# A change to a kernel

A Trainium2 kernel in Tile for eight cores. Each change is traced through the code before it is run; then its result is given, and at the end why.

## The inputs

From the reference program:

~~~python
kernel_name = 'mk_seq_preln_d1_jaxref_r4_c3c013'
~~~

The reference program's inputs, by name, type and shape, before any split over the cores:

~~~text
L0_attn_x: bfloat16 [4, 2048, 512]
L0_attn_time_maa_k: bfloat16 [1, 1, 512]
L0_attn_time_maa_v: bfloat16 [1, 1, 512]
L0_attn_time_maa_r: bfloat16 [1, 1, 512]
L0_attn_time_maa_g: bfloat16 [1, 1, 512]
L0_attn_time_decay: bfloat16 [32, 1]
L0_attn_time_faaaa: bfloat16 [32, 1]
L0_attn_Wr: bfloat16 [512, 512]
L0_attn_Wk: bfloat16 [512, 512]
L0_attn_Wv: bfloat16 [512, 512]
L0_attn_Wg: bfloat16 [512, 512]
L0_attn_Wo: bfloat16 [512, 512]
L0_attn_gamma: bfloat16 [512]
L0_attn_beta: bfloat16 [512]
L0_ffn_W0: bfloat16 [2048, 512]
L0_ffn_bias0: bfloat16 [2048]
L0_ffn_W1: bfloat16 [512, 2048]
L0_ffn_bias1: bfloat16 [512]
~~~

## The kernel

This version passes the check below.

~~~python
from concourse import mybir, bass
BF = mybir.dt.bfloat16
F32 = mybir.dt.float32
I32 = mybir.dt.int32
ALU = mybir.AluOpType
ACT = mybir.ActivationFunctionType
AX = mybir.AxisListType
P = 128
C = 512
NB = 4
NT = 8
H = 32
NF = 16
EPS_LN = 1e-5
EPS_GN = 1e-5 * 144
def input_shard_spec():
    return {}
def kernel(tc, ins, outs):
    nc = tc.nc
    ins = {k: v[tuple(slice(None) for _ in v.shape)] for k, v in ins.items()}
    outs = [o[tuple(slice(None) for _ in o.shape)] for o in outs]
    out = outs[0]
    V, S, G, PE = nc.vector, nc.scalar, nc.gpsimd, nc.tensor
    from contextlib import ExitStack
    with ExitStack() as es:
        sb = es.enter_context(tc.sbuf_pool(name="sb", bufs=1))
        wk = es.enter_context(tc.sbuf_pool(name="wk", bufs=2))
        ps = es.enter_context(tc.psum_pool(name="ps", bufs=1))
        dr = es.enter_context(tc.tile_pool(name="dr", bufs=1, space=bass.MemoryType.DRAM))
        es.enter_context(tc.manual_schedule(engines={mybir.EngineType.Pool}))
        es_early = ExitStack()
        ea = es_early.enter_context(tc.sbuf_pool(name="ea", bufs=1))
        tpb = ps.tile([P, 512], F32, name="tpb")
        half = [0]
        def pmm(name, tag="mm", dt=F32):
            if tag == "tp":
                half[0] ^= 1
                t = tpb[:, 256 * half[0]:256 * half[0] + 256]
                return t if dt == F32 else t.bitcast(dt)
            n = 512 * (1 if dt == F32 else 2)
            return ps.tile([P, n], dt, name=name, tag=tag, bufs={"mm": 3, "sc": 2, "y": 2}[tag])
        def x4(name):
            return ea.tile([P, NB, 512], BF, name=name, tag="x4", bufs=3)
        pid_s = nc.sync.partition_id()
        xf = ins["L0_attn_x"].flatten_outer_dims()
        x = sb.tile([P, NT, C], BF, name="x")
        xh = ea.tile([1, C], BF, name="xh")
        for q in range(4):
            src = xf[bass.ds(pid_s * 1024 + q * 256, 256), :].rearrange("(t p) c -> p t c", p=P)
            nc.sync.dma_start(x[:, 2 * q:2 * q + 2, :], src)
            if q == 0:
                nc.sync.dma_start(xh[:], xf[bass.ds((pid_s * 1024 + 8191) % 8192, 1), :])
        def wT_load(pool, name, nb_out, nb_in):
            t = pool.tile([P, nb_in, nb_out * P], BF, name="wT_" + name)
            nc.sync.dma_start_transpose(t[:], ins[name])
            return t
        td = ins["L0_attn_time_decay"].flatten()
        tdm = ea.tile([8, NB], BF, name="tdm")
        nc.gpsimd.dma_start(tdm[:], td.rearrange("(b h) -> h b", h=8))
        tdu = ea.tile([P, 2, H], BF, name="tdu")
        nc.gpsimd.dma_start(tdu[:, 0, :], td.partition_broadcast(P))
        nc.gpsimd.dma_start(tdu[:, 1, :], ins["L0_attn_time_faaaa"].flatten().partition_broadcast(P))
        vr = ea.tile([40, P], BF, name="vr")
        for i, n in enumerate(["time_maa_k", "time_maa_v", "time_maa_r", "time_maa_g"]):
            nc.scalar.dma_start(vr[4 * i:4 * i + 4, :], ins["L0_attn_" + n].flatten().rearrange("(b p) -> b p", p=P))
        wv_nat = x4("wv_nat")
        nc.scalar.dma_start(wv_nat[:], ins["L0_attn_Wv"].rearrange("(o p) c -> p o c", p=P))
        nc.gpsimd.dma_start(vr[16:20, :], ins["L0_attn_gamma"].rearrange("(b p) -> b p", p=P))
        nc.gpsimd.dma_start(vr[20:24, :], ins["L0_attn_beta"].rearrange("(b p) -> b p", p=P))
        nc.gpsimd.dma_start(vr[24:40, :], ins["L0_ffn_bias0"].rearrange("(b p) -> b p", p=P))
        b1bc = sb.tile([P, C], BF, name="b1bc")
        nc.gpsimd.dma_start(b1bc[:], ins["L0_ffn_bias1"].partition_broadcast(P))
        wkT = wT_load(ea, "L0_attn_Wk", 4, 4)
        wrT = wT_load(ea, "L0_attn_Wr", 4, 4)
        wgT = wT_load(ea, "L0_attn_Wg", 4, 4)
        woT = wT_load(sb, "L0_attn_Wo", 4, 4)
        w0T = wT_load(sb, "L0_ffn_W0", NF, 4)
        w1T = wT_load(sb, "L0_ffn_W1", 4, NF)
        ident = sb.tile([P, P], BF, name="ident")
        V.memset(ident[:], 1.0)
        G.affine_select(out=ident[:], in_=ident[:], pattern=[[1, P]], compare_op=ALU.is_equal, fill=0.0, base=0, channel_multiplier=-1)
        cen = ea.tile([P, P], BF, name="cen")
        blk = sb.tile([P, 8, 16], BF, name="blk")
        V.memset(blk[:], 1.0)
        G.affine_select(out=blk[:], in_=blk[:], pattern=[[-16, 8], [0, 16]], compare_op=ALU.is_ge, fill=0.0, base=0, channel_multiplier=1)
        G.affine_select(out=blk[:], in_=blk[:], pattern=[[16, 8], [0, 16]], compare_op=ALU.is_ge, fill=0.0, base=15, channel_multiplier=-1)
        V.scalar_tensor_tensor(cen[:], blk[:].rearrange("p a b -> p (a b)"), -1.0 / 16, ident[:], ALU.mult, ALU.add)
        sel = ea.tile([8, P], BF, name="sel")
        V.memset(sel[:], 1.0)
        G.affine_select(out=sel[:], in_=sel[:], pattern=[[1, P]], compare_op=ALU.is_ge, fill=0.0, base=0, channel_multiplier=-16)
        G.affine_select(out=sel[:], in_=sel[:], pattern=[[-1, P]], compare_op=ALU.is_ge, fill=0.0, base=15, channel_multiplier=16)
        par = sb.tile([P, 2], F32, name="par")
        V.tensor_reduce(par[:], blk[:, :, 0:1].rearrange("p (g two) o -> p two (g o)", two=2), AX.X, ALU.add)
        pid_v = nc.vector.partition_id()
        alt = ea.tile([P, 4, 2], F32, name="alt")
        V.memset(alt[:, :, 0:1], 0.0)
        V.memset(alt[:, :, 1:2], 1.0)
        hm = sb.tile([P, 1], F32, name="hm")
        V.tensor_copy(hm[:], alt[:].rearrange("p a b -> p (a b)")[:, bass.ds(pid_v, 1)])
        hmb = ea.tile([1, 1], BF, name="hmb")
        V.tensor_copy(hmb[:], hm[0:1, :])
        e63 = ea.tile([P, 1], F32, name="e63")
        c64 = ea.tile([P, 17], F32, name="c64")
        ci = ea.tile([P, 64], F32, name="ci")
        Et = ea.tile([P, 64], F32, name="Et")
        Mt = ea.tile([P, 64], BF, name="Mt")
        It = ea.tile([P, 64], BF, name="It")
        V.memset(Mt[:], 1.0)
        V.memset(It[:], 1.0)
        for q in range(2):
            r = slice(64 * q, 64 * q + 64)
            G.iota(e63[r, :], [[0, 1]], base=63, channel_multiplier=-1, allow_small_or_imprecise_dtypes=True)
            G.iota(Et[r, :], [[1, 64]], base=-1, channel_multiplier=-1, allow_small_or_imprecise_dtypes=True)
            G.affine_select(out=It[r, :], in_=It[r, :], pattern=[[1, 64]], compare_op=ALU.is_equal, fill=0.0, base=0, channel_multiplier=-1)
            G.affine_select(out=Mt[r, :], in_=Mt[r, :], pattern=[[1, 64]], compare_op=ALU.is_gt, fill=0.0, base=0, channel_multiplier=-1)
        G.iota(c64[:], [[64, 17]], base=0, channel_multiplier=0, allow_small_or_imprecise_dtypes=True)
        G.iota(ci[:], [[1, 64]], base=0, channel_multiplier=0, allow_small_or_imprecise_dtypes=True)
        v01 = sb.tile([P, NT, 16, 2, 32], BF, name="v01")
        def v01_pad(i):
            G.memset(v01[64:128, i, :, 0, :], 0.0)
            G.memset(v01[0:64, i, :, 1, :], 0.0)
        def rsqrt(o, var, n, scale, eps, tag):
            v = wk.tile([P, n], F32, name="rs_v" + tag, bufs=2)
            t = wk.tile([P, n], I32, name="rs_t" + tag, bufs=2)
            a = wk.tile([P, n], F32, name="rs_a" + tag, bufs=2)
            b = wk.tile([P, n], F32, name="rs_b" + tag, bufs=2)
            y = wk.tile([P, n], F32, name="rs_y" + tag, bufs=2)
            y2 = wk.tile([P, n], F32, name="rs_z" + tag, bufs=2)
            V.tensor_scalar(v[:], var, scale, eps, ALU.mult, ALU.add)
            V.tensor_scalar(t[:], v[:].bitcast(I32), 1, None, ALU.arith_shift_right)
            V.tensor_scalar(y[:].bitcast(I32), t[:], -1.0, 1597463007.0, ALU.mult, ALU.add)
            V.tensor_tensor(a[:], y[:], y[:], ALU.mult)
            V.scalar_tensor_tensor(b[:], a[:], -0.5, v[:], ALU.mult, ALU.mult)
            V.scalar_tensor_tensor(y2[:], b[:], 1.5, y[:], ALU.add, ALU.mult)
            V.tensor_tensor(a[:], y2[:], y2[:], ALU.mult)
            V.scalar_tensor_tensor(b[:], a[:], -0.5, v[:], ALU.mult, ALU.mult)
            V.scalar_tensor_tensor(o, b[:], 1.5, y2[:], ALU.add, ALU.mult)
        lwrow = ea.tile([P, H], F32, name="lwrow")
        S.activation(lwrow[:], tdu[:, 0, :], ACT.Exp)
        V.tensor_scalar(lwrow[:], lwrow[:], 1e30, -1.0, ALU.min, ALU.mult)
        lp = pmm("lp", "tp")
        PE.matmul(lp[:, 0:NB], sel[:], tdm[:], start=True, stop=True)
        lwP = ea.tile([P, NB], F32, name="lwP")
        S.activation(lwP[:], lp[:, 0:NB], ACT.Exp)
        V.tensor_scalar(lwP[:], lwP[:], 1e30, -1.0, ALU.min, ALU.mult)
        kwt = ea.tile([P, H, 16], BF, name="kwt")
        S.activation(kwt[:], lwrow[:].unsqueeze(2).to_broadcast([P, H, 16]), ACT.Exp, scale=e63[:])
        w64 = sb.tile([P, 17, NB], F32, name="w64")
        for b in range(NB):
            S.activation(w64[:, :, b], c64[:], ACT.Exp, scale=lwP[:, b:b + 1])
        rwt = sb.tile([P, NB, 64], BF, name="rwt")
        for b in range(NB):
            S.activation(rwt[:, b, :], ci[:], ACT.Exp, scale=lwP[:, b:b + 1])
        vt = pmm("vt", "tp", BF)
        PE.transpose(vt[:, 0:40], vr[:], ident[0:40, 0:40])
        vec = sb.tile([P, 40], F32, name="vec")
        V.tensor_copy(vec[:], vt[:, 0:40])
        def maa(i, b):
            return vec[:, 4 * i + b:4 * i + b + 1]
        wvT = ea.tile([P, NB, C], BF, name="wvT")
        def wv_centre():
            for b in range(NB):
                t = pmm("wvp")
                for o in range(4):
                    PE.matmul(t[:, o * P:(o + 1) * P], wv_nat[:, o, b * P:(b + 1) * P], cen[:], start=True, stop=True)
                S.copy(wvT[:, b, :], t[:])
        O = 8
        xT = ea.tile([P, NB, 1024 + O], BF, name="xT")
        dT = ea.tile([P, NB, 1024], BF, name="dT")
        mv = ea.tile([P, NT + 1, 2], F32, name="mv")
        rst = ea.tile([P, NT + 1], F32, name="rst")
        V.memset(mv[:, 0, :], 1.0)
        xnh = ea.tile([1, C], BF, name="xnh")
        kT = sb.tile([P, NB, 1024], BF, name="kT")
        Sall = ea.tile([P, 17, NB, 32], F32, name="Sall")
        V.memset(Sall[:, 0], 0.0)
        D = sb.tile([P, 4, 8, 64], BF, name="D")
        G.tensor_scalar(Et[:], Et[:], 0.0, None, ALU.max)
        xkvs, kvs = {}, {}
        def decay_table(g):
            lwg = lwrow[:].rearrange("p (b g q) -> p g b q", b=4, g=4, q=2)[:, g]
            ug = tdu[:, 1, :].rearrange("p (b g q) -> p g b q", b=4, g=4, q=2)[:, g]
            da = wk.tile([P, 4, 2, 64], F32, name="da", tag="f2k", bufs=2)
            Eb = Et[:].unsqueeze(1).unsqueeze(1).to_broadcast([P, 4, 2, 64])
            Mb = Mt[:].unsqueeze(1).to_broadcast([P, 8, 64])
            Ib = It[:].unsqueeze(1).unsqueeze(1).to_broadcast([P, 4, 2, 64])
            G.tensor_tensor(da[:], lwg.unsqueeze(3).to_broadcast([P, 4, 2, 64]), Eb, ALU.mult)
            dg = ea.tile([P, 8, 64], BF, name="dg")
            S.activation(dg[:], da[:].rearrange("p b q i -> p (b q) i"), ACT.Exp)
            V.tensor_tensor(dg[:], dg[:], Mb, ALU.mult)
            ud = ea.tile([P, 4, 2, 64], BF, name="ud")
            G.tensor_tensor(ud[:], ug.unsqueeze(3).to_broadcast([P, 4, 2, 64]), Ib, ALU.mult)
            V.tensor_tensor(D[:, g], dg[:], ud[:].rearrange("p b q i -> p (b q) i"), ALU.add)
        def ln1(q):
            lo, hi = q * 256, (q + 1) * 256
            if q == 0:
                sth = ea.tile([1, 6], F32, name="sth")
                V.bn_stats(sth[:], xh[:])
                V.bn_aggr(mv[0:1, 0, :], sth[:])
            for i in (2 * q, 2 * q + 1):
                st = wk.tile([P, 6], F32, name="st", bufs=4)
                V.bn_stats(st[:], x[:, i, :])
                V.bn_aggr(mv[:, 1 + i, :], st[:])
            c0 = 2 * q + (1 if q else 0)
            c1 = 2 * q + 3
            rsqrt(rst[:, c0:c1], mv[:, c0:c1, 1], c1 - c0, 1.0, EPS_LN, "l" if q else "h")
            tp = pmm("xtp", "y", BF)
            for j, i in enumerate((2 * q, 2 * q + 1)):
                xi = ea.tile([P, C], BF, name="xn", bufs=2)
                V.tensor_scalar(xi[:], x[:, i, :], mv[:, 1 + i, 0:1], rst[:, 1 + i:2 + i], ALU.subtract, ALU.mult)
                for b in range(NB):
                    PE.transpose(tp[:, b * 256 + j * P:b * 256 + (j + 1) * P], xi[:, b * P:(b + 1) * P], ident[:])
            if q == 0:
                V.tensor_scalar(xnh[:], xh[:], mv[0:1, 0, 0:1], rst[0:1, 0:1], ALU.subtract, ALU.mult)
                hp = pmm("hp", "tp")
                for b in range(NB):
                    PE.matmul(hp[:, b:b + 1], xnh[0:1, b * P:(b + 1) * P], hmb[0:1, 0:1], start=True, stop=True)
                V.tensor_copy(xT[:, :, O - 1:O], hp[:, 0:NB].unsqueeze(2))
            S.copy(xT[:, :, O + lo:O + hi], tp[:].rearrange("p (b t) -> p b t", b=NB))
            V.tensor_tensor(dT[:, :, lo:hi], xT[:, :, O + lo - 1:O + hi - 1], xT[:, :, O + lo:O + hi], ALU.subtract)
        def kv_mix(q):
            lo, hi = q * 256, (q + 1) * 256
            xkv = x4("xkv")
            xk, xv = xkv[:, :, 0:256], xkv[:, :, 256:512]
            for b in range(NB):
                V.tensor_scalar(xk[:, b, :], dT[:, b, lo:hi], maa(0, b), None, ALU.mult)
                S.activation(xv[:, b, :], dT[:, b, lo:hi], ACT.Copy, scale=maa(1, b))
            V.tensor_tensor(xk, xk, xT[:, :, O + lo:O + hi], ALU.add)
            G.tensor_tensor(xv, xv, xT[:, :, O + lo:O + hi], ALU.add)
            xkvs[q] = (xk, xv)
        def k_proj(q, m):
            lo, hi = q * 256, (q + 1) * 256
            t = pmm("kp")
            for mm in range(2):
                for b in range(NB):
                    PE.matmul(t[:, mm * 256:mm * 256 + 256], wkT[:, b, (m + mm) * P:(m + mm + 1) * P], xkvs[q][0][:, b, :], start=(b == 0), stop=(b == NB - 1))
            S.copy(kT[:, m:m + 2, lo:hi], t[:].rearrange("p (m t) -> p m t", m=2))
        def v_proj(q, j):
            i = 2 * q + j
            t = pmm("vp", "sc")
            for b in range(NB):
                PE.matmul(t[:], xkvs[q][1][:, b, j * P:(j + 1) * P], wvT[:, b, :], start=(b == 0), stop=(b == NB - 1))
            for c in range(2):
                r = slice(64 * c, 64 * c + 64)
                S.copy(v01[r, i, :, c, :], t[r, :].rearrange("p (a c) -> p a c", c=32))
        def kw_make(i):
            tk = pmm("tk", "tp", BF)
            for b in range(NB):
                PE.transpose(tk[:, b * P:(b + 1) * P], kT[:, b, i * P:(i + 1) * P], ident[:])
            kw = wk.tile([P, C], BF, name="kw", bufs=2)
            V.tensor_tensor(kw[:], tk[:, 0:C], kwt[:].rearrange("p h n -> p (h n)"), ALU.mult)
            kvs[i] = kw
        def kv_outer(i):
            kw = kvs[i]
            kv = pmm("kv", "tp")
            for p in range(16):
                b, g = p // 4, p % 4
                PE.matmul(kv[32 * g:32 * g + 32, b * 64:b * 64 + 64], kw[:, 32 * p:32 * p + 32],
                          v01[:, i, p].rearrange("p q c -> p (q c)"), start=True, stop=True,
                          tile_position=(0, 32 * g))
            kvv = kv[:, 0:256].rearrange("p (b q c) -> p q b c", b=4, q=2)
            for h in range(2):
                c = 2 * i + h
                V.tensor_tensor(Sall[:, c + 1], Sall[:, c], w64[:, 1, :].unsqueeze(2).to_broadcast([P, NB, 32]), ALU.mult)
                V.tensor_tensor(Sall[:, c + 1], Sall[:, c + 1], kvv[:, h], ALU.add)
        rT = sb.tile([P, NB, 1024], BF, name="rT")
        gT = sb.tile([P, NB, 1024], BF, name="gT")
        rg = {}
        def r_mix(hf):
            lo, hi = hf * 512, (hf + 1) * 512
            xr = x4("xr")
            for b in range(NB):
                V.tensor_scalar(xr[:, b, :], dT[:, b, lo:hi], maa(2, b), None, ALU.mult)
            V.tensor_tensor(xr[:], xr[:], xT[:, :, O + lo:O + hi], ALU.add)
            rg[0, hf] = xr
        def g_mix(hf):
            lo, hi = hf * 512, (hf + 1) * 512
            xg = x4("xg")
            for b in range(NB):
                S.activation(xg[:, b, :], dT[:, b, lo:hi], ACT.Copy, scale=maa(3, b))
                if hf == 0:
                    G.tensor_tensor(xg[:, b, :], xg[:, b, :], xT[:, b, O + lo:O + hi], ALU.add)
            if hf == 1:
                V.tensor_tensor(xg[:], xg[:], xT[:, :, O + lo:O + hi], ALU.add)
            rg[1, hf] = xg
        def r_proj(hf, m):
            lo, hi = hf * 512, (hf + 1) * 512
            t = pmm("rp")
            for b in range(NB):
                PE.matmul(t[:], wrT[:, b, m * P:(m + 1) * P], rg[0, hf][:, b, :], start=(b == 0), stop=(b == NB - 1))
            S.copy(rT[:, m, lo:hi], t[:])
        def g_proj(hf, m):
            lo, hi = hf * 512, (hf + 1) * 512
            t = pmm("gp")
            for b in range(NB):
                PE.matmul(t[:], wgT[:, b, m * P:(m + 1) * P], rg[1, hf][:, b, :], start=(b == 0), stop=(b == NB - 1))
            S.activation(gT[:, m, lo:hi], t[:], ACT.Silu)
        v01_pad(0)
        v01_pad(1)
        ln1(0)
        kv_mix(0)
        wv_centre()
        ln1(1)
        for q in range(4):
            if q < 3:
                v01_pad(2 * q + 2)
                v01_pad(2 * q + 3)
            k_proj(q, 0)
            if q < 3:
                kv_mix(q + 1)
            k_proj(q, 2)
            if q:
                kv_outer(2 * q - 2)
                kv_outer(2 * q - 1)
            if q < 2:
                ln1(q + 2)
            if q == 2:
                r_mix(0)
            v_proj(q, 0)
            v_proj(q, 1)
            kw_make(2 * q)
            kw_make(2 * q + 1)
            if q < 3:
                decay_table(q)
            else:
                g_mix(0)
        r_proj(0, 0)
        kv_outer(6)
        kv_outer(7)
        Sx = ea.tile([P, 9, NB * 32], BF, name="Sx")
        Sme = ea.tile([P, NB * 32], BF, name="Sme")
        V.tensor_copy(Sme[:], Sall[:, 16].rearrange("p b c -> p (b c)"))
        V.memset(Sx[:, 0], 0.0)
        decay_table(3)
        with tc.collective(replica_groups=[list(range(8))], shared_outs=[Sx[:]], sems=1) as cc:
            n = cc.remote_dma_broadcast_einops(Sx[:, 1:9, :], Sme[:], remote_sem=cc.sems[0], repeat="R p f -> S p R f")
            cc.wait_inc(cc.sems[0], n, acquire=[Sx[:]])
        r_proj(0, 1)
        r_proj(0, 2)
        r_proj(0, 3)
        Sin = ea.tile([P, NB, 32], F32, name="Sin")
        sc3 = sb.tile([P, 16, NB, 32], BF, name="sc3")
        def states(c, E):
            if c == 0:
                V.tensor_scalar(Sin[:].rearrange("p b c -> p (b c)"), Sx[:].rearrange("p r f -> p (r f)")[:, bass.ds(pid_v * 128, 128)], hm[:], None, ALU.mult)
            sc2 = wk.tile([P, 4, NB, 32], F32, name="sc2", tag="f2k", bufs=2)
            E.tensor_tensor(sc2[:], w64[:, c:c + 4, :].unsqueeze(3).to_broadcast([P, 4, NB, 32]),
                            Sin[:].unsqueeze(1).to_broadcast([P, 4, NB, 32]), ALU.mult)
            E.tensor_tensor(sc3[:, c:c + 4], sc2[:], Sall[:, c:c + 4], ALU.add)
        smask = blk[:].rearrange("p a b -> p (a b)").rearrange("p (g c) -> p g c", g=4)
        x1s, zTs = {}, {}
        def attn(i):
            ts = slice(i * P, (i + 1) * P)
            L = {}
            def prep():
                L["rAB"] = rAB = wk.tile([P, NB, 2, 2, 64], BF, name="rAB", bufs=2)
                rTi = rT[:, :, ts].rearrange("p b (q i) -> p b q i", q=2)
                for s in range(2):
                    S.activation(rAB[:, :, :, s, :], rTi, ACT.Copy, scale=par[:, s:s + 1])
                L["rw"] = rw = wk.tile([P, NB, 2, 64], BF, name="rw", bufs=2)
                V.tensor_tensor(rw[:], rTi, rwt[:].unsqueeze(2).to_broadcast([P, NB, 2, 64]), ALU.mult)
            def scores(g):
                t = pmm("scp", "sc")
                for q in range(2):
                    for b in range(NB):
                        c = 2 * i + q
                        PE.matmul(t[64 * q:64 * q + 64, b * 128:(b + 1) * 128], kT[32 * g:32 * g + 32, b, c * 64:c * 64 + 64],
                                  L["rAB"][32 * g:32 * g + 32, b, q].rearrange("p a i -> p (a i)"), start=True, stop=True,
                                  tile_position=(32 * g, 64 * q))
                L[g] = a = wk.tile([P, NB, 2, 64], BF, name="attm", bufs=5)
                V.tensor_tensor(a[:].rearrange("p b q i -> p (b q) i"), t[:].rearrange("p (h i) -> p h i", i=64), D[:, g], ALU.mult)
            def expand():
                L["sbd"] = sbd = wk.tile([P, 2, NB, 4, 32], BF, name="sbd", bufs=2)
                V.tensor_tensor(sbd[:].rearrange("p q b g c -> p (q b) g c"),
                                sc3[:, 2 * i:2 * i + 2].rearrange("p q b c -> p (q b) c").unsqueeze(2).to_broadcast([P, 8, 4, 32]),
                                smask.unsqueeze(1).to_broadcast([P, 8, 4, 32]), ALU.mult)
            def inter():
                L["yp"] = yp = pmm("yp", "y")
                for q in range(2):
                    for b in range(NB):
                        PE.matmul(yp[64 * q:64 * q + 64, b * P:(b + 1) * P], L["rw"][:, b, q],
                                  L["sbd"][:, q, b].rearrange("p g c -> p (g c)"), start=(b == 0), stop=False, tile_position=(0, 64 * q),
                                  skip_group_check=True)
            def av(gs):
                yp = L["yp"]
                for g in gs:
                    for b in range(NB):
                        for s in range(2):
                            h = 8 * b + 2 * g + s
                            for q in range(2):
                                PE.matmul(yp[64 * q:64 * q + 64, h * 16:h * 16 + 16], L[g][:, b, s, :],
                                          v01[:, i, 4 * b + g, q, 16 * s:16 * s + 16], start=False, stop=True,
                                          tile_position=(0, 64 * q), skip_group_check=True)
            def norm():
                yp = L["yp"]
                ysb = wk.tile([P, C], BF, name="ysb", bufs=2)
                ysq = wk.tile([P, C], F32, name="ysq", tag="f2k", bufs=2)
                S.activation(ysq[:], yp[:], ACT.Square)
                S.copy(ysb[:], yp[:])
                vs = wk.tile([P, H], F32, name="vs", bufs=2)
                V.tensor_reduce(vs[:], ysq[:].rearrange("p (h n) -> p h n", n=16), AX.X, ALU.add)
                rs = wk.tile([P, H], F32, name="rs", bufs=2)
                rsqrt(rs[:], vs[:], H, 1.0 / 16, EPS_GN, "g")
                L["yn"] = yn = wk.tile([P, C], BF, name="yn", bufs=2)
                V.tensor_tensor(yn[:].rearrange("p (h n) -> p h n", n=16), ysb[:].rearrange("p (h n) -> p h n", n=16),
                                rs[:].unsqueeze(2).to_broadcast([P, H, 16]), ALU.mult)
            def gate():
                ty = pmm("ty", "tp", BF)
                for b in range(NB):
                    PE.transpose(ty[:, b * P:(b + 1) * P], L["yn"][:, b * P:(b + 1) * P], ident[:])
                zn = wk.tile([P, NB, P], BF, name="zn", bufs=2)
                for b in range(NB):
                    S.activation(zn[:, b, :], ty[:, b * P:(b + 1) * P], ACT.Identity, bias=vec[:, 20 + b:21 + b], scale=vec[:, 16 + b:17 + b])
                L["z"] = z = wk.tile([P, NB, P], BF, name="z", bufs=2)
                V.tensor_tensor(z[:], zn[:], gT[:, :, ts], ALU.mult)
            def oproj():
                o = pmm("op", "y")
                for b in range(NB):
                    PE.matmul(o[:], L["z"][:, b, :], woT[:, b, :], start=(b == 0), stop=(b == NB - 1))
                x1 = wk.tile([P, C], BF, name="x1", bufs=2)
                V.tensor_tensor(x1[:], o[:], x[:, i, :], ALU.add)
                st = wk.tile([P, 6], F32, name="st2", bufs=2)
                mv2 = wk.tile([P, 2], F32, name="mv2", bufs=2)
                V.bn_stats(st[:], x1[:])
                V.bn_aggr(mv2[:], st[:])
                rs2 = wk.tile([P, 1], F32, name="rs2", bufs=2)
                rsqrt(rs2[:], mv2[:, 1:2], 1, 1.0, EPS_LN, "2")
                L["x2"] = x2 = wk.tile([P, C], BF, name="x2", bufs=2)
                V.tensor_scalar(x2[:], x1[:], mv2[:, 0:1], rs2[:], ALU.subtract, ALU.mult)
                x1s[i] = x1b = wk.tile([P, C], BF, name="x1b", bufs=5)
                V.tensor_tensor(x1b[:], x1[:], b1bc[:], ALU.add)
            def ln2t():
                if i % 2 == 0:
                    zTs[i // 2] = wk.tile([P, NB, 256], BF, name="zT", bufs=2)
                tz = pmm("tz", "tp", BF)
                for b in range(NB):
                    PE.transpose(tz[:, b * P:(b + 1) * P], L["x2"][:, b * P:(b + 1) * P], ident[:])
                S.copy(zTs[i // 2][:, :, (i % 2) * P:(i % 2 + 1) * P], tz[:, 0:512].rearrange("p (b t) -> p b t", b=NB))
            return [(-2.0, prep), (0.0, lambda: scores(0)), (0.6, lambda: scores(1)), (0.7, expand), (1.5, lambda: scores(2)), (2.2, lambda: scores(3)),
                    (2.6, inter), (3.2, lambda: av((0, 1))), (4.2, lambda: av((2, 3))), (4.3, norm), (8.5, gate), (10.5, oproj), (14.0, ln2t)]
        la, pieces, cc = None, None, None
        of = out.flatten_outer_dims().rearrange("(r t p) c -> r t p c", r=8, t=NT)
        NDR = 3
        def send(i, ot):
            sem = cc.sems[i]
            n = cc.remote_dma_broadcast_einops(pieces[i][:], ot[:], remote_sem=sem, repeat="R p f -> S R p f" if i < NDR else "R p f -> S p R f")
            cc.wait_inc(sem, n, acquire=[pieces[i][:]])
            nc.sync.dma_start(of[:, i] if i < NDR else of[:, i].rearrange("r p c -> p r c"), pieces[i][:])
        def ffn(j):
            L = {}
            def up(f):
                if f == 0:
                    L["h"] = la.tile([P, NF, 256], BF, name="hT", bufs=2)
                t = pmm("fp")
                for b in range(NB):
                    PE.matmul(t[:, 0:256], w0T[:, b, f * P:(f + 1) * P], zTs[j][:, b, :], start=(b == 0), stop=(b == NB - 1))
                S.activation(L["h"][:, f, :], t[:, 0:256], ACT.Gelu, bias=vec[:, 24 + f:25 + f])
            def down(s, k):
                i = 2 * j + s
                if k == 0:
                    L["e"] = pmm("ep")
                e = L["e"]
                for f in range(4 * k, 4 * k + 4):
                    PE.matmul(e[:], L["h"][:, f, s * P:(s + 1) * P], w1T[:, f, :], start=(f == 0), stop=(f == NF - 1))
                if k == 3:
                    ot = wk.tile([P, C], BF, name="ot", bufs=2)
                    V.tensor_tensor(ot[:], e[:], x1s[i][:], ALU.add)
                    send(i, ot)
            return [(0.53, lambda f=f: up(f)) for f in range(NF)] + [(1.05, lambda s=s, k=k: down(s, k)) for s in range(2) for k in range(4)]
        units = []
        def spread(work, t0, t1):
            total = sum(d for d, _ in work)
            t = 0.0
            for d, fn in work:
                units.append((t0 + (t1 - t0) * t / total, fn))
                t += d
        starts = [0.0, 6.0] + [15.0 + 13.0 * k for k in range(6)]
        for i, t0 in enumerate(starts):
            units += [(t0 + d, fn) for d, fn in attn(i)]
        units += [(0.5, lambda: states(0, V)), (1.0, lambda: g_mix(1)), (1.1, lambda: r_mix(1))]
        units += [(1.2 + 0.1 * k, lambda k=k: states(4 * k, G)) for k in (1, 2, 3)]
        spread([(1.05, lambda m=m: g_proj(0, m)) for m in range(NB)] + [(1.05, lambda m=m: r_proj(1, m)) for m in range(NB)]
               + [(1.05, lambda m=m: g_proj(1, m)) for m in range(NB)], 0.2, 16.0)
        for j, (t0, t1) in enumerate([(21.0, 47.0), (47.0, 73.0), (73.0, 95.0), (95.0, 112.0)]):
            spread(ffn(j), t0, t1)
        units.sort(key=lambda u: u[0])
        cces = ExitStack()
        for t, fn in units:
            if la is None and t >= 16.0:
                es_early.close()
                la = es.enter_context(tc.sbuf_pool(name="la", bufs=1))
                pieces = [dr.tile([8, P, C], BF, name=f"piece{i}") if i < NDR else la.tile([P, 8, C], BF, name=f"piece{i}") for i in range(NT)]
                cc = cces.enter_context(tc.collective(replica_groups=[list(range(8))], shared_outs=[p[:] for p in pieces], sems=NT))
            fn()
        cces.close()
~~~

## The check

Each version is built for the chip and then run in the instruction-level simulator with its race detector on. The run must end, and the outputs must be finite and agree with the reference within bounds. A version can fail by a data race, a semaphore race, a deadlock, NaN or inf, wrong values, a read of memory that it has not written, or a refusal by the build. The simulator fills memory that was never written with NaN and refuses most reads of bytes that still belong to an earlier tile. Tile gives a tile its slot at its first write; tiles of one tag take their slots in the order in which the code first writes them, while other ready work may be reordered; a deadlock over slots is found when the kernel is built.

## Change 1, to the kernel above

~~~diff
--- before.py
+++ after.py
@@ -60,16 +60,12 @@
         tdu = ea.tile([P, 2, H], BF, name="tdu")
         nc.gpsimd.dma_start(tdu[:, 0, :], td.partition_broadcast(P))
         nc.gpsimd.dma_start(tdu[:, 1, :], ins["L0_attn_time_faaaa"].flatten().partition_broadcast(P))
-        vr = ea.tile([40, P], BF, name="vr")
+        vr = ea.tile([16, P], BF, name="vr")
+        vr2 = ea.tile([24, P], BF, name="vr2")
         for i, n in enumerate(["time_maa_k", "time_maa_v", "time_maa_r", "time_maa_g"]):
             nc.scalar.dma_start(vr[4 * i:4 * i + 4, :], ins["L0_attn_" + n].flatten().rearrange("(b p) -> b p", p=P))
         wv_nat = x4("wv_nat")
         nc.scalar.dma_start(wv_nat[:], ins["L0_attn_Wv"].rearrange("(o p) c -> p o c", p=P))
-        nc.gpsimd.dma_start(vr[16:20, :], ins["L0_attn_gamma"].rearrange("(b p) -> b p", p=P))
-        nc.gpsimd.dma_start(vr[20:24, :], ins["L0_attn_beta"].rearrange("(b p) -> b p", p=P))
-        nc.gpsimd.dma_start(vr[24:40, :], ins["L0_ffn_bias0"].rearrange("(b p) -> b p", p=P))
-        b1bc = sb.tile([P, C], BF, name="b1bc")
-        nc.gpsimd.dma_start(b1bc[:], ins["L0_ffn_bias1"].partition_broadcast(P))
         wkT = wT_load(ea, "L0_attn_Wk", 4, 4)
         wrT = wT_load(ea, "L0_attn_Wr", 4, 4)
         wgT = wT_load(ea, "L0_attn_Wg", 4, 4)
@@ -103,22 +99,24 @@
         c64 = ea.tile([P, 17], F32, name="c64")
         ci = ea.tile([P, 64], F32, name="ci")
         Et = ea.tile([P, 64], F32, name="Et")
-        Mt = ea.tile([P, 64], BF, name="Mt")
         It = ea.tile([P, 64], BF, name="It")
-        V.memset(Mt[:], 1.0)
         V.memset(It[:], 1.0)
         for q in range(2):
             r = slice(64 * q, 64 * q + 64)
             G.iota(e63[r, :], [[0, 1]], base=63, channel_multiplier=-1, allow_small_or_imprecise_dtypes=True)
             G.iota(Et[r, :], [[1, 64]], base=-1, channel_multiplier=-1, allow_small_or_imprecise_dtypes=True)
             G.affine_select(out=It[r, :], in_=It[r, :], pattern=[[1, 64]], compare_op=ALU.is_equal, fill=0.0, base=0, channel_multiplier=-1)
-            G.affine_select(out=Mt[r, :], in_=Mt[r, :], pattern=[[1, 64]], compare_op=ALU.is_gt, fill=0.0, base=0, channel_multiplier=-1)
+        for q in range(2):
+            r = slice(64 * q, 64 * q + 64)
+            G.affine_select(out=Et[r, :], in_=Et[r, :], pattern=[[1, 64]], compare_op=ALU.is_gt, fill=1e34, base=0, channel_multiplier=-1)
         G.iota(c64[:], [[64, 17]], base=0, channel_multiplier=0, allow_small_or_imprecise_dtypes=True)
         G.iota(ci[:], [[1, 64]], base=0, channel_multiplier=0, allow_small_or_imprecise_dtypes=True)
-        v01 = sb.tile([P, NT, 16, 2, 32], BF, name="v01")
-        def v01_pad(i):
-            G.memset(v01[64:128, i, :, 0, :], 0.0)
-            G.memset(v01[0:64, i, :, 1, :], 0.0)
+        v = sb.tile([P, NT, C], BF, name="v")
+        nc.gpsimd.dma_start(vr2[0:4, :], ins["L0_attn_gamma"].rearrange("(b p) -> b p", p=P))
+        nc.gpsimd.dma_start(vr2[4:8, :], ins["L0_attn_beta"].rearrange("(b p) -> b p", p=P))
+        nc.gpsimd.dma_start(vr2[8:24, :], ins["L0_ffn_bias0"].rearrange("(b p) -> b p", p=P))
+        b1bc = sb.tile([P, C], BF, name="b1bc")
+        nc.gpsimd.dma_start(b1bc[:], ins["L0_ffn_bias1"].partition_broadcast(P))
         def rsqrt(o, var, n, scale, eps, tag):
             v = wk.tile([P, n], F32, name="rs_v" + tag, bufs=2)
             t = wk.tile([P, n], I32, name="rs_t" + tag, bufs=2)
@@ -137,12 +135,13 @@
             V.scalar_tensor_tensor(o, b[:], 1.5, y2[:], ALU.add, ALU.mult)
         lwrow = ea.tile([P, H], F32, name="lwrow")
         S.activation(lwrow[:], tdu[:, 0, :], ACT.Exp)
-        V.tensor_scalar(lwrow[:], lwrow[:], 1e30, -1.0, ALU.min, ALU.mult)
+        V.tensor_scalar(lwrow[:], lwrow[:], 1e4, 1e-30, ALU.min, ALU.max)
+        V.tensor_scalar(lwrow[:], lwrow[:], -1.0, None, ALU.mult)
         lp = pmm("lp", "tp")
         PE.matmul(lp[:, 0:NB], sel[:], tdm[:], start=True, stop=True)
         lwP = ea.tile([P, NB], F32, name="lwP")
         S.activation(lwP[:], lp[:, 0:NB], ACT.Exp)
-        V.tensor_scalar(lwP[:], lwP[:], 1e30, -1.0, ALU.min, ALU.mult)
+        V.tensor_scalar(lwP[:], lwP[:], 1e4, -1.0, ALU.min, ALU.mult)
         kwt = ea.tile([P, H, 16], BF, name="kwt")
         S.activation(kwt[:], lwrow[:].unsqueeze(2).to_broadcast([P, H, 16]), ACT.Exp, scale=e63[:])
         w64 = sb.tile([P, 17, NB], F32, name="w64")
@@ -152,9 +151,13 @@
         for b in range(NB):
             S.activation(rwt[:, b, :], ci[:], ACT.Exp, scale=lwP[:, b:b + 1])
         vt = pmm("vt", "tp", BF)
-        PE.transpose(vt[:, 0:40], vr[:], ident[0:40, 0:40])
+        PE.transpose(vt[:, 0:16], vr[:], ident[0:16, 0:16])
         vec = sb.tile([P, 40], F32, name="vec")
-        V.tensor_copy(vec[:], vt[:, 0:40])
+        V.tensor_copy(vec[:, 0:16], vt[:, 0:16])
+        def late_vectors():
+            vt2 = pmm("vt2", "tp", BF)
+            PE.transpose(vt2[:, 0:24], vr2[:], ident[0:24, 0:24])
+            V.tensor_copy(vec[:, 16:40], vt2[:, 0:24])
         def maa(i, b):
             return vec[:, 4 * i + b:4 * i + b + 1]
         wvT = ea.tile([P, NB, C], BF, name="wvT")
@@ -175,41 +178,42 @@
         Sall = ea.tile([P, 17, NB, 32], F32, name="Sall")
         V.memset(Sall[:, 0], 0.0)
         D = sb.tile([P, 4, 8, 64], BF, name="D")
-        G.tensor_scalar(Et[:], Et[:], 0.0, None, ALU.max)
-        xkvs, kvs = {}, {}
+        xkvs, kvs, last_xn = {}, {}, []
+        NOSYNC = mybir.DependencyInfo(mybir.DependencyClass.NoSync, mybir.DependencyReason.DATA)
         def decay_table(g):
             lwg = lwrow[:].rearrange("p (b g q) -> p g b q", b=4, g=4, q=2)[:, g]
             ug = tdu[:, 1, :].rearrange("p (b g q) -> p g b q", b=4, g=4, q=2)[:, g]
             da = wk.tile([P, 4, 2, 64], F32, name="da", tag="f2k", bufs=2)
             Eb = Et[:].unsqueeze(1).unsqueeze(1).to_broadcast([P, 4, 2, 64])
-            Mb = Mt[:].unsqueeze(1).to_broadcast([P, 8, 64])
             Ib = It[:].unsqueeze(1).unsqueeze(1).to_broadcast([P, 4, 2, 64])
             G.tensor_tensor(da[:], lwg.unsqueeze(3).to_broadcast([P, 4, 2, 64]), Eb, ALU.mult)
             dg = ea.tile([P, 8, 64], BF, name="dg")
             S.activation(dg[:], da[:].rearrange("p b q i -> p (b q) i"), ACT.Exp)
-            V.tensor_tensor(dg[:], dg[:], Mb, ALU.mult)
             ud = ea.tile([P, 4, 2, 64], BF, name="ud")
             G.tensor_tensor(ud[:], ug.unsqueeze(3).to_broadcast([P, 4, 2, 64]), Ib, ALU.mult)
             V.tensor_tensor(D[:, g], dg[:], ud[:].rearrange("p b q i -> p (b q) i"), ALU.add)
         def ln1(q):
             lo, hi = q * 256, (q + 1) * 256
+            for i in (2 * q, 2 * q + 1):
+                st = wk.tile([P, 6], F32, name="st", bufs=4)
+                bi = V.bn_stats(st[:], x[:, i, :])
+                if last_xn:
+                    tc.add_manual_dep(bi.ins if hasattr(bi, "ins") else bi, last_xn[-1], NOSYNC, reason="finish the previous tokens first")
+                V.bn_aggr(mv[:, 1 + i, :], st[:])
             if q == 0:
                 sth = ea.tile([1, 6], F32, name="sth")
                 V.bn_stats(sth[:], xh[:])
                 V.bn_aggr(mv[0:1, 0, :], sth[:])
-            for i in (2 * q, 2 * q + 1):
-                st = wk.tile([P, 6], F32, name="st", bufs=4)
-                V.bn_stats(st[:], x[:, i, :])
-                V.bn_aggr(mv[:, 1 + i, :], st[:])
             c0 = 2 * q + (1 if q else 0)
             c1 = 2 * q + 3
             rsqrt(rst[:, c0:c1], mv[:, c0:c1, 1], c1 - c0, 1.0, EPS_LN, "l" if q else "h")
             tp = pmm("xtp", "y", BF)
             for j, i in enumerate((2 * q, 2 * q + 1)):
                 xi = ea.tile([P, C], BF, name="xn", bufs=2)
-                V.tensor_scalar(xi[:], x[:, i, :], mv[:, 1 + i, 0:1], rst[:, 1 + i:2 + i], ALU.subtract, ALU.mult)
+                xo = V.tensor_scalar(xi[:], x[:, i, :], mv[:, 1 + i, 0:1], rst[:, 1 + i:2 + i], ALU.subtract, ALU.mult)
                 for b in range(NB):
                     PE.transpose(tp[:, b * 256 + j * P:b * 256 + (j + 1) * P], xi[:, b * P:(b + 1) * P], ident[:])
+            last_xn.append((xo.ins if hasattr(xo, "ins") else xo).name)
             if q == 0:
                 V.tensor_scalar(xnh[:], xh[:], mv[0:1, 0, 0:1], rst[0:1, 0:1], ALU.subtract, ALU.mult)
                 hp = pmm("hp", "tp")
@@ -240,9 +244,7 @@
             t = pmm("vp", "sc")
             for b in range(NB):
                 PE.matmul(t[:], xkvs[q][1][:, b, j * P:(j + 1) * P], wvT[:, b, :], start=(b == 0), stop=(b == NB - 1))
-            for c in range(2):
-                r = slice(64 * c, 64 * c + 64)
-                S.copy(v01[r, i, :, c, :], t[r, :].rearrange("p (a c) -> p a c", c=32))
+            S.copy(v[:, i, :], t[:])
         def kw_make(i):
             tk = pmm("tk", "tp", BF)
             for b in range(NB):
@@ -255,9 +257,10 @@
             kv = pmm("kv", "tp")
             for p in range(16):
                 b, g = p // 4, p % 4
-                PE.matmul(kv[32 * g:32 * g + 32, b * 64:b * 64 + 64], kw[:, 32 * p:32 * p + 32],
-                          v01[:, i, p].rearrange("p q c -> p (q c)"), start=True, stop=True,
-                          tile_position=(0, 32 * g))
+                for q in range(2):
+                    r = slice(64 * q, 64 * q + 64)
+                    PE.matmul(kv[32 * g:32 * g + 32, b * 64 + q * 32:b * 64 + q * 32 + 32], kw[r, 32 * p:32 * p + 32],
+                              v[r, i, 32 * p:32 * p + 32], start=True, stop=True, tile_position=(64 * q, 32 * g))
             kvv = kv[:, 0:256].rearrange("p (b q c) -> p q b c", b=4, q=2)
             for h in range(2):
                 c = 2 * i + h
@@ -295,16 +298,11 @@
             for b in range(NB):
                 PE.matmul(t[:], wgT[:, b, m * P:(m + 1) * P], rg[1, hf][:, b, :], start=(b == 0), stop=(b == NB - 1))
             S.activation(gT[:, m, lo:hi], t[:], ACT.Silu)
-        v01_pad(0)
-        v01_pad(1)
         ln1(0)
         kv_mix(0)
         wv_centre()
         ln1(1)
         for q in range(4):
-            if q < 3:
-                v01_pad(2 * q + 2)
-                v01_pad(2 * q + 3)
             k_proj(q, 0)
             if q < 3:
                 kv_mix(q + 1)
@@ -316,6 +314,7 @@
                 ln1(q + 2)
             if q == 2:
                 r_mix(0)
+                late_vectors()
             v_proj(q, 0)
             v_proj(q, 1)
             kw_make(2 * q)
@@ -374,23 +373,24 @@
                 V.tensor_tensor(sbd[:].rearrange("p q b g c -> p (q b) g c"),
                                 sc3[:, 2 * i:2 * i + 2].rearrange("p q b c -> p (q b) c").unsqueeze(2).to_broadcast([P, 8, 4, 32]),
                                 smask.unsqueeze(1).to_broadcast([P, 8, 4, 32]), ALU.mult)
-            def inter():
-                L["yp"] = yp = pmm("yp", "y")
-                for q in range(2):
-                    for b in range(NB):
-                        PE.matmul(yp[64 * q:64 * q + 64, b * P:(b + 1) * P], L["rw"][:, b, q],
-                                  L["sbd"][:, q, b].rearrange("p g c -> p (g c)"), start=(b == 0), stop=False, tile_position=(0, 64 * q),
-                                  skip_group_check=True)
             def av(gs):
+                if gs[0] == 0:
+                    L["yp"] = pmm("yp", "y")
                 yp = L["yp"]
                 for g in gs:
                     for b in range(NB):
                         for s in range(2):
                             h = 8 * b + 2 * g + s
                             for q in range(2):
-                                PE.matmul(yp[64 * q:64 * q + 64, h * 16:h * 16 + 16], L[g][:, b, s, :],
-                                          v01[:, i, 4 * b + g, q, 16 * s:16 * s + 16], start=False, stop=True,
-                                          tile_position=(0, 64 * q), skip_group_check=True)
+                                r = slice(64 * q, 64 * q + 64)
+                                PE.matmul(yp[r, h * 16:h * 16 + 16], L[g][r, b, s, :], v[r, i, h * 16:h * 16 + 16], start=(h == 0), stop=False,
+                                          tile_position=(64 * q, 64 * q), skip_group_check=True)
+            def inter():
+                for b in range(NB):
+                    for q in range(2):
+                        PE.matmul(L["yp"][64 * q:64 * q + 64, b * P:(b + 1) * P], L["rw"][:, b, q],
+                                  L["sbd"][:, q, b].rearrange("p g c -> p (g c)"), start=False, stop=True, tile_position=(0, 64 * q),
+                                  skip_group_check=True)
             def norm():
                 yp = L["yp"]
                 ysb = wk.tile([P, C], BF, name="ysb", bufs=2)
@@ -437,36 +437,44 @@
                     PE.transpose(tz[:, b * P:(b + 1) * P], L["x2"][:, b * P:(b + 1) * P], ident[:])
                 S.copy(zTs[i // 2][:, :, (i % 2) * P:(i % 2 + 1) * P], tz[:, 0:512].rearrange("p (b t) -> p b t", b=NB))
             return [(-2.0, prep), (0.0, lambda: scores(0)), (0.6, lambda: scores(1)), (0.7, expand), (1.5, lambda: scores(2)), (2.2, lambda: scores(3)),
-                    (2.6, inter), (3.2, lambda: av((0, 1))), (4.2, lambda: av((2, 3))), (4.3, norm), (8.5, gate), (10.5, oproj), (14.0, ln2t)]
+                    (4.0, lambda: av((0, 1))), (5.0, lambda: av((2, 3))), (5.2, inter), (5.3, norm), (10.5, gate), (13.0, oproj), (18.0, ln2t)]
         la, pieces, cc = None, None, None
         of = out.flatten_outer_dims().rearrange("(r t p) c -> r t p c", r=8, t=NT)
-        NDR = 3
-        def send(i, ot):
-            sem = cc.sems[i]
-            n = cc.remote_dma_broadcast_einops(pieces[i][:], ot[:], remote_sem=sem, repeat="R p f -> S R p f" if i < NDR else "R p f -> S p R f")
-            cc.wait_inc(sem, n, acquire=[pieces[i][:]])
-            nc.sync.dma_start(of[:, i] if i < NDR else of[:, i].rearrange("r p c -> p r c"), pieces[i][:])
-        def ffn(j):
+        NDR = 2
+        LAST = NT - 1
+        def send(k, i, ot, c0, c1):
+            sem = cc.sems[k]
+            n = cc.remote_dma_broadcast_einops(pieces[k][:], ot[:, c0:c1], remote_sem=sem, repeat="R p f -> S R p f" if k < NDR else "R p f -> S p R f")
+            cc.wait_inc(sem, n, acquire=[pieces[k][:]])
+            nc.sync.dma_start(of[:, i] if k < NDR else of[:, i, :, c0:c1].rearrange("r p c -> p r c"), pieces[k][:])
+        def ffn(tiles):
             L = {}
+            n = P * len(tiles)
+            zo = (tiles[0] % 2) * P
             def up(f):
                 if f == 0:
                     L["h"] = la.tile([P, NF, 256], BF, name="hT", bufs=2)
                 t = pmm("fp")
                 for b in range(NB):
-                    PE.matmul(t[:, 0:256], w0T[:, b, f * P:(f + 1) * P], zTs[j][:, b, :], start=(b == 0), stop=(b == NB - 1))
-                S.activation(L["h"][:, f, :], t[:, 0:256], ACT.Gelu, bias=vec[:, 24 + f:25 + f])
-            def down(s, k):
-                i = 2 * j + s
+                    PE.matmul(t[:, 0:n], w0T[:, b, f * P:(f + 1) * P], zTs[tiles[0] // 2][:, b, zo:zo + n], start=(b == 0), stop=(b == NB - 1))
+                S.activation(L["h"][:, f, 0:n], t[:, 0:n], ACT.Gelu, bias=vec[:, 24 + f:25 + f])
+            def down(s, k, c0=0, c1=C):
+                i = tiles[s]
                 if k == 0:
                     L["e"] = pmm("ep")
-                e = L["e"]
+                    if c0 == 0:
+                        L["ot"] = wk.tile([P, C], BF, name="ot", bufs=2)
+                e, ot = L["e"], L["ot"]
                 for f in range(4 * k, 4 * k + 4):
-                    PE.matmul(e[:], L["h"][:, f, s * P:(s + 1) * P], w1T[:, f, :], start=(f == 0), stop=(f == NF - 1))
+                    PE.matmul(e[:, c0:c1], L["h"][:, f, s * P:(s + 1) * P], w1T[:, f, c0:c1], start=(f == 0), stop=(f == NF - 1))
                 if k == 3:
-                    ot = wk.tile([P, C], BF, name="ot", bufs=2)
-                    V.tensor_tensor(ot[:], e[:], x1s[i][:], ALU.add)
-                    send(i, ot)
-            return [(0.53, lambda f=f: up(f)) for f in range(NF)] + [(1.05, lambda s=s, k=k: down(s, k)) for s in range(2) for k in range(4)]
+                    V.tensor_tensor(ot[:, c0:c1], e[:, c0:c1], x1s[i][:, c0:c1], ALU.add)
+                    send(i if c0 == 0 else NT, i, ot, c0, c1)
+            work = [(0.0021 * n, lambda f=f: up(f)) for f in range(NF)]
+            for s, i in enumerate(tiles):
+                for c0, c1 in ([(0, C)] if i < LAST else [(0, 256), (256, 512)]):
+                    work += [(1.05 * (c1 - c0) / C, lambda s=s, k=k, c0=c0, c1=c1: down(s, k, c0, c1)) for k in range(4)]
+            return work
         units = []
         def spread(work, t0, t1):
             total = sum(d for d, _ in work)
@@ -474,22 +482,23 @@
             for d, fn in work:
                 units.append((t0 + (t1 - t0) * t / total, fn))
                 t += d
-        starts = [0.0, 6.0] + [15.0 + 13.0 * k for k in range(6)]
+        starts = [0.0, 4.0] + [12.0 * k for k in range(1, 7)]
         for i, t0 in enumerate(starts):
             units += [(t0 + d, fn) for d, fn in attn(i)]
         units += [(0.5, lambda: states(0, V)), (1.0, lambda: g_mix(1)), (1.1, lambda: r_mix(1))]
         units += [(1.2 + 0.1 * k, lambda k=k: states(4 * k, G)) for k in (1, 2, 3)]
         spread([(1.05, lambda m=m: g_proj(0, m)) for m in range(NB)] + [(1.05, lambda m=m: r_proj(1, m)) for m in range(NB)]
-               + [(1.05, lambda m=m: g_proj(1, m)) for m in range(NB)], 0.2, 16.0)
-        for j, (t0, t1) in enumerate([(21.0, 47.0), (47.0, 73.0), (73.0, 95.0), (95.0, 112.0)]):
-            spread(ffn(j), t0, t1)
+               + [(1.05, lambda m=m: g_proj(1, m)) for m in range(NB)], 0.2, 20.0)
+        for tiles, t0, t1 in (((0, 1), 22.5, 48.0), ((2, 3), 48.0, 72.0), ((4, 5), 72.0, 92.0), ((6,), 92.0, 101.0), ((7,), 101.0, 110.0)):
+            spread(ffn(tiles), t0, t1)
         units.sort(key=lambda u: u[0])
         cces = ExitStack()
         for t, fn in units:
-            if la is None and t >= 16.0:
+            if la is None and t >= 21.0:
                 es_early.close()
                 la = es.enter_context(tc.sbuf_pool(name="la", bufs=1))
-                pieces = [dr.tile([8, P, C], BF, name=f"piece{i}") if i < NDR else la.tile([P, 8, C], BF, name=f"piece{i}") for i in range(NT)]
-                cc = cces.enter_context(tc.collective(replica_groups=[list(range(8))], shared_outs=[p[:] for p in pieces], sems=NT))
+                pieces = [dr.tile([8, P, C], BF, name=f"piece{i}") if i < NDR else la.tile([P, 8, C if i < LAST else 256], BF, name=f"piece{i}")
+                          for i in range(NT + 1)]
+                cc = cces.enter_context(tc.collective(replica_groups=[list(range(8))], shared_outs=[p[:] for p in pieces], sems=NT + 1))
             fn()
         cces.close()
~~~

### Trace

1. Hunks in order.
 - `vr` shrinks to 16 rows. New `vr2` [24,P] takes gamma, beta and bias0; `b1bc` loads later.
 - `Mt` goes. `Et` gets an `affine_select` with fill 1e34.
 - `v01` (zero-padded) and `v01_pad` become `v` [P,8,512].
 - The decay clamps become 1e4 and 1e-30.
 - `vt` is 16 wide. `late_vectors` transposes `vr2` into `tpb` and fills `vec[:, 16:40]`.
 - `decay_table` drops the mask product.
 - `ln1` reorders its statistics and adds a NoSync edge.
 - `v_proj` makes one copy.
 - `kv_outer` issues two K=64 matmuls per p, at row tiles 0 and 64, into one half of `tpb`.
 - `av` opens `yp` and uses tiles (64q,64q); `inter` follows it.
 - Unit times move. `NDR` is 2, the last tile is sent in two halves, and there are nine pieces and nine semaphores.
 - `ffn` takes a list of tiles. The early pool closes at 21.

2. `vr2`: rows 0:4, 4:8 and 8:24 are written by three DMAs, so all 24 rows exist before `PE.transpose(vt2[:, 0:24], vr2[:], ident[0:24, 0:24])`. `vec[:, 0:16]` holds indices 4i+b up to 15, which is what `maa` reads. Columns 16 to 39 are written at q == 2, traced before any `gate` or `up`, so the first reader finds them.

3. Does the large fill overflow? `Et` starts as i-p-1 and is kept where i-p > 0, so kept values are 0..62; the others become 1e34. `lwrow` lies in [-1e4, -1e-30]. The product lies in [-1e38, -1e4], inside fp32, and its Exp is 0. Kept entries give exp(lw·(i-p-1)), as before. No infinity and no 0·inf arises. `lwP` at -1e4 gives exponents no lower than about -1e7, which also give 0. The mask product is replaced exactly.

4. Name check: inside `rsqrt`, `v` is a local of that function, and the comprehension's `v` is its own scope. `v_proj`, `kv_outer` and `av` see the outer tile. `S.copy(v[:, i, :], t[:])` writes all 128 partitions before `kv_outer(i)` and `av` read them.

5. The NoSync edge runs from a `bn_stats` in `ln1(q)` to the preceding quarter's last `xn`. Both are on VectorE, and the target does not depend on later statistics, so no cycle forms from the printed lines. Whether the `.ins` attribute exists is handled by both branches of the `hasattr` test.

6. `kv_outer`: for p = 0, g = 0, b = 0 the trips are
 - q = 0: `kw[0:64, 0:32]`, `v[0:64, i, 0:32]`, output `kv[0:32, 0:32]`, tile (0, 0);
 - q = 1: `kw[64:128, 0:32]`, `v[64:128, i, 0:32]`, output `kv[0:32, 32:64]`, tile (64, 0).
 For p = 1 they are tiles (0,32) and (64,32), on partitions 32..63. For p = 15 they are (0,96) and (64,96), columns 192:256. Arithmetic: `kw` rows 0..63 with `v` rows 0..63 give chunk 0, the rest chunk 1, as `kvv` expects. Each output is disjoint and uses start=True, with nothing accumulating, so cleared bits do no harm. The values are right if the writes land.

7. Can the two writes of one p overlap in time? They use different row groups (0-63 and 64-127), and `kv` is a view of `tpb`, one 2 KiB bank. Both write partitions 32g..32g+31, hence the same bank and quadrant. The Trainium skill's tensor engine page says matmuls on different tiles run concurrently, about 4 ns apart; 32 columns take at least 13 ns of array time. The PSUM page says different row tiles may not access one bank at the same time, that software must synchronise them, and that two such writes to one bank × quadrant raise a collision from four fp32 columns upward. Here there are 32 columns.

8. Is there a wait between them? Both are on TensorE, in the same tile, at disjoint columns. No semaphore stands in the loop, and TensorE issue order alone does not separate the writes of different row tiles. The removed form used `tile_position=(0, 32 * g)` with all 128 rows: every matmul shared the row groups, and only the column tile changed. The zero padding of `v01` made that possible, and its removal takes that protection away. This is followed to a bank conflict.

9. `scores` keeps one row tile g per PSUM tile: each `pmm("scp", "sc")` sees only (32g, 0) and (32g, 64). It does not share the fault.

10. `av`: q = 0 writes partitions 0..63 from row tile 0, and q = 1 writes 64..127 from row tile 64, both in the `yp` bank. The quadrants differ; the measured collision is per bank × quadrant, though the vendor's rule speaks of the whole bank. That makes this pair a second, weaker exposure. Bits: h = 0 is the first matmul of each q and clears its quadrants; later columns find clear bits and overwrite, and `inter` then adds. The sums are correct. `inter` at K=128 uses all row groups, so it shares rows with either q.

11. Slots. `attm` has 5: tile 1's `scores(1)` at 4.6 is the sixth, and slot 0 is last read by `av((0,1))` at 4.0. `scores(3)` at 6.2 is the eighth and needs the slot read at 5.0. `x1b` has 5: the sixth is written at 61, and the first is freed near 40. `zT`: the third is written at 54, and the first's ups end near 35. `ln2t(1)` at 22.0 precedes the first `up` at 22.5. No slot cycle appears.

12. Sends: k = 0..6 whole, k = 7 and 8 the two halves of tile 7, with pieces [P,8,256]; nine semaphores, one each. `ot` is allocated at c0 == 0, k == 0, and its halves are disjoint. Space: `v` saves 8 KiB; piece2 moves into SBUF for 8 KiB, and pieces 7 and 8 total the old 8. The last early-pool readers, `g_proj(1, m)`, run before 20, ahead of the close at 21.

13. Weighing: the arithmetic, slots, names and semaphores hold. The fault met first is in `kv_outer(0)`: pairs at row tiles 0 and 64 writing one bank and quadrant with nothing ordering them. It recurs for all 16 values of p and all eight tiles. `av` is weaker and comes later. The forecast is a PSUM bank conflict; the remaining doubt is whether the detector treats neighbouring TensorE row-tile writes as unordered.

Verdict before the run: it fails with a data race (chance of passing: 30 in 100).

### Result

The version failed with a data race.

~~~text
concourse.bass_interp.WorkerRaceCondition: Worker process crashed during simulation: 1 (exit code 1), 2 (exit code 1), 3 (exit code 1), 4 (exit code 1), 5 (exit code 1), 6 (exit code 1), 7 (exit code 1), 8 (exit code 1)
Worker 1 raised bass_rust.PsumBankConflict: PSUM bank conflict (core 0): PE WRITE(tpb_110) and the earlier PE WRITE(tpb_110) both use PSUM bank 0, partitions 0-31, and nothing orders them: the earlier instruction is PE instruction #190 and engine PE is only synchronized with PE instructions through #164. PSUM collision: two Tensor Engine matmuls from different row tiles (stationary operands at SBUF partitions 0 and 64, tiling mode 64x32) write the same PSUM bank quadrant (partitions 0-31 and 0-31) without ordering. The PE array runs different row tiles of one tiling mode concurrently; on trn2  [cut]
Prior Instruction I-476 :  PE Matmult wait:S[Activation_88]>=29 out=[dt.float32@tpb_110_set:[[512, 32], [1, 32]]] in=[dt.bfloat16@v_189_set:[[4096, 64], [1, 32]], dt.bfloat16@kw_430_set:[[512, 64], [1, 32]]] start_tensor_calc=True stop_tensor_calc=True tile_size=(64, 32) tile_position=(0, 0) ldweights=False  layer=timed_kernel
Current Instruction I-477 :  PE Matmult out=[dt.float32@tpb_110_set+32:[[512, 32], [1, 32]]] in=[dt.bfloat16@v_189_set+262144:[[4096, 64], [1, 32]], dt.bfloat16@kw_430_set+32768:[[512, 64], [1, 32]]] start_tensor_calc=True stop_tensor_calc=True tile_size=(64, 32) tile_position=(64, 0) ldweights=False  layer=timed_kernel
Prior Instruction Traceback:
File "kernel.py", line 311, in kernel
kv_outer(2 * q - 2)
File "kernel.py", line 262, in kv_outer
PE.matmul(kv[32 * g:32 * g + 32, b * 64 + q * 32:b * 64 + q * 32 + 32], kw[r, 32 * p:32 * p + 32],
~~~

## Trying a fix

Steps 7 and 8 found it: I-476 and I-477 are p = 0's pair in `kv_outer`, at tile positions (0, 0) and (64, 0), both writing partitions 0-31 of `tpb_110`. Each row tile needs its own bank throughout; eight banks are taken, so q = 1 borrows a "y" slot.

~~~diff
--- before.py
+++ after.py
@@ -255,16 +255,16 @@
         def kv_outer(i):
             kw = kvs[i]
-            kv = pmm("kv", "tp")
+            kv = (pmm("kv", "tp"), pmm("kv1", "y"))
             for p in range(16):
                 b, g = p // 4, p % 4
                 for q in range(2):
                     r = slice(64 * q, 64 * q + 64)
-                    PE.matmul(kv[32 * g:32 * g + 32, b * 64 + q * 32:b * 64 + q * 32 + 32], kw[r, 32 * p:32 * p + 32],
+                    PE.matmul(kv[q][32 * g:32 * g + 32, b * 32:b * 32 + 32], kw[r, 32 * p:32 * p + 32],
                               v[r, i, 32 * p:32 * p + 32], start=True, stop=True, tile_position=(64 * q, 32 * g))
-            kvv = kv[:, 0:256].rearrange("p (b q c) -> p q b c", b=4, q=2)
+            kvv = [t[:, 0:128].rearrange("p (b c) -> p b c", b=4) for t in kv]
             for h in range(2):
                 c = 2 * i + h
                 V.tensor_tensor(Sall[:, c + 1], Sall[:, c], w64[:, 1, :].unsqueeze(2).to_broadcast([P, NB, 32]), ALU.mult)
-                V.tensor_tensor(Sall[:, c + 1], Sall[:, c + 1], kvv[:, h], ALU.add)
+                V.tensor_tensor(Sall[:, c + 1], Sall[:, c + 1], kvv[h], ALU.add)
         rT = sb.tile([P, NB, 1024], BF, name="rT")
         gT = sb.tile([P, NB, 1024], BF, name="gT")
~~~

`tpb` now sees row tile 0 only, and row tile 64 writes only the "y" bank. The bank count stays eight. Each "y" slot is freed by readers traced earlier, so no slot cycle should form beside `xtp` and, later, `yp`. The remaining risk is `av`, whose (0, 0) and (64, 64) tiles share a bank in different quadrants, followed by `inter` in another tiling mode. The message counts quadrants and one mode, so a pass is likelier. Chance of passing: 77 in 100.

The patched version passed the check.

The run confirms that the bank conflict is gone and that no slot deadlock forms; the patched version was not run on a chip. The patch cures the fault and keeps the K=64 split. It gives up a "y" slot per `kv_outer` call, shared with `xtp`. The forecast's "row tile 64 writes only the "y" bank" is false: `scores(2)` writes from `kT[64:96]` into "sc". The try's "Each row tile needs its own bank throughout" is stricter than the fault reported: a wait between the two writes, or different quadrants, would also avoid a write to one bank and quadrant from two row tiles at once. `av` still writes one `yp` bank from two row tiles, in different quadrants, which the vendor's rule for the whole bank speaks against and the check lets pass.

## Why change 1 failed

By the Trainium skill's PSUM page, different row tiles may not write one bank × quadrant at once, and software must order them. Before the change, the zero-padded `v01` let every matmul of `kv_outer` and `av` span all row groups, so only the column tile changed there. A chip is harmed too: that page measured error 1004 from four fp32 columns per matmul upward, and here there are 32.

The trace in hindsight. The forecast was right, and steps 6 to 8 decided it. The result settles the doubt in step 13: the detector does treat neighbouring row-tile writes as unordered. Step 10's weaker exposure in `av`, two quadrants of one bank, is left as it was in the patched version, which passed; the message faults two writes to the same bank quadrant.

To carry over. When a full-height matmul is split into row tiles, check that matmuls of one tiling mode at different row positions do not write the same PSUM bank and quadrant without a wait or an explicit drain, even at disjoint columns.
